# A change to a kernel

A Trainium2 kernel in raw Bass. Each change is traced through the code before it is run; then its result is given, and at the end why.

## The inputs

From the reference program:

~~~python
kernel_name = 'mk_hybrid_d1_jaxref_r8_2d2a67'
~~~

The reference program's inputs, by name, type and shape:

~~~text
L0_attn_a_q: float32 [16, 512, 128]
L0_attn_a_Wq: float32 [128, 128]
L0_attn_a_Wk: float32 [128, 128]
L0_attn_a_Wv: float32 [128, 128]
L0_attn_a_Wo: float32 [128, 128]
L0_attn_a_gamma: float32 [16]
L0_attn_b_norm_weight: float32 [128]
L0_attn_b_Lambda_re: float32 [32]
L0_attn_b_Lambda_im: float32 [32]
L0_attn_b_log_step: float32 [32]
L0_attn_b_B_re: float32 [32, 128]
L0_attn_b_B_im: float32 [32, 128]
L0_attn_b_C_re: float32 [128, 32]
L0_attn_b_C_im: float32 [128, 32]
L0_attn_b_D: float32 [128]
L0_ffn_ln_w: float32 [128]
L0_ffn_ln_b: float32 [128]
L0_ffn_Wqkv: float32 [1536, 128]
L0_ffn_Wout_l: float32 [128, 512]
L0_ffn_rt_q: float32 [1, 128]
L0_ffn_rt_kv: float32 [1, 128]
L0_ffn_gamma: float32 [128]
L0_ffn_Wq: float32 [512, 128]
L0_ffn_Wkv: float32 [1024, 128]
L0_ffn_Wout_h: float32 [128, 512]
L0_ffn_null_kv: float32 [2, 8, 64]
L0_ffn_null_q: float32 [128]
~~~

## The kernel

This version passes the check below. Parts that the changes do not touch are left out, as marked.

~~~python
from contextlib import ExitStack
import numpy as np
import concourse.bass as bass
from concourse import mybir
F32 = mybir.dt.float32
BF16 = mybir.dt.bfloat16
F32R = mybir.dt.float32r
ALU = mybir.AluOpType
ACT = mybir.ActivationFunctionType
AX = mybir.AxisListType.X
P = 128
B, S, E = 16, 512, 128
NT = S // P
T = B * NT
BANK = 512
RH, RD = 16, 8
HEADS = [(u % 4) * 4 + u // 4 for u in range(RH)]
RCOLS = sum(P * (t + 1) for t in range(NT))
RDIAG = [P * t for t in range(NT)]
RREST = [0, 2 * BANK - P, 2 * BANK, BANK]
H, DH, W = 8, 64, 64
HP = H // 2
NQ, NKV = 64, 128
ITERS = 50
FETCH = 9.0 / 8.0
UNITS = 2 * NT
HU = H // 2
# ... lines 28 to 34 left out
def host_constants():
    f = np.float32
    c = {}
    c["ident"] = np.eye(P, dtype=f)
    ns = np.zeros((P, 2, 2 * RH), f)
    for p in range(P):
        for o in range(2):
            ns[p, o, RH * o + p % RH] = 1
    c["norm_sel"] = ns.reshape(P, -1)
# ... lines 44 to 50 stand in the diff
    rows[:2 * B, 1] = k
    rows[:2 * B, 2] = k + 1
    rows[B:2 * B, 3] = 1
    c["router_rows"] = rows
    sg = np.zeros((P, 2), f)
    for g in range(4):
# ... lines 57 to 60 left out
def wait(e, sem, v):
    if isinstance(v, int) and v <= 0:
        return
    e.wait_ge(sem, v)
# ... lines 65 to 72 left out
class Semaphores:
    def __init__(self, nc, K, kind):
        self.nc, self.K, self.kind = nc, K, kind
        self.old, self.sems = K["stale"], []
    def __call__(self, name):
        name = self.kind + name
        if name not in self.K["sems"]:
            self.K["sems"][name] = self.K["ctx"].enter_context(self.nc.semaphore(name))
# ... lines 81 to 89 left out
        self.e, self.sem, self.n = e, sem, 0
# ... lines 91 to 94 left out
def stage_rbf(nc, K, A):
    with ExitStack() as ctx:
        sb = lambda n, s, d=F32: ctx.enter_context(nc.sbuf_tensor("r_" + n, s, d))
        ps = lambda n, s, d=F32: ctx.enter_context(nc.psum_tensor("r_" + n, s, d))
        sem = Semaphores(nc, K, "r_")
# ... lines 100 to 102 left out
        RING = 5
# ... lines 104 to 113 left out
        pr = sb("pr", [P, RING, 2, RCOLS])
        ot = sb("ot", [P, S])
# ... lines 116 to 155 left out
        s_mv = sem("mv")
        s_pv = sem("pv")
        s_ot = sem("ot")
# ... lines 159 to 161 left out
        s_nb = sem("nb")
# ... lines 163 to 173 left out
        NORMS = 6 * RD
        ROWS = NORMS + 6
# ... lines 176 to 204 left out
        def _(sp):
            x_d = A["x"].rearrange("(t p) d -> p t d", p=P)
            for q in range(len(XQ) - 1):
                t = slice(XQ[q], XQ[q + 1])
                if q == 1:
                    sp.wait_ge(s_one, 1)
                    for o in range(2):
                        at = NORMS + 3 * (1 - o)
# ... lines 213 to 282 left out
                        mm = nc.tensor.transpose(bank[:, j * P:(j + 1) * P], z[:, j, :], K["ident"][:])
# ... lines 284 to 351 left out
            def output(b, last):
                pe.wait_ge(s_ot, b + 1)
                pe.wait_ge(*left_by(last, 4))
                wait(pe, s_xa, b)
                for j in range(NT):
                    mm = nc.tensor.matmul(misc[:, j * P:(j + 1) * P], ot[:, j * P:(j + 1) * P], K["wo"][:],
                                          start=True, stop=True)
                mm.then_inc(s_wo, 1)
# ... lines 360 to 434 left out
            def exps(n, cols, src, ready, done):
                act.wait_ge(ready, n + 1)
                nc.scalar.activation(pr[:, n % RING, :, cols], src, ACT.Exp).then_inc(done, 1)
# ... lines 438 to 474 left out
            def scaled(tiles, k):
                link(nc.vector.tensor_scalar(rstd[:, tiles], K["mv"][:, tiles, 1], 1e-5, None, ALU.add))
                dve.wait_ge(s_sd, k)
                link(nc.vector.reciprocal(rstd[:, tiles], rstd[:, tiles]))
# ... lines 479 to 549 left out
            nc.vector.scalar_tensor_tensor(nbias[:, REST], K["mv"][:, REST, 0], -1.0, rstd[:, REST],
                                           ALU.mult, ALU.mult).then_inc(s_nb, 1)
# ... lines 552 to 583 left out
def stage_light(nc, K, tag, C=None):
    with ExitStack() as ctx:
        sb = lambda n, s, d=F32: ctx.enter_context(nc.sbuf_tensor(tag + "l_" + n, s, d))
        ps = lambda n, s, d=F32: ctx.enter_context(nc.psum_tensor(tag + "l_" + n, s, d))
        sem = Semaphores(nc, K, "l_")
        PW = P + W
# ... lines 590 to 593 left out
        qt = sb("qt", [P, 2, HP, S])
        kt = sb("kt", [P, 2, HP, S])
        vv = sb("vv", [P, 2, NT, 2, 2, 2, DH])
        vs = sb("vs", [P, 2, NT, 2, 2, DH])
        nb = sb("nb", [P, 2, HU])
        sums = sb("sums", [P, 2, HU])
        rs = sb("rs", [P, 2, HU])
        p = sb("p", [P, 2, HU, PW])
        pn = sb("pn", [P, 2, HU * PW])
        pt = sb("pt", [P, 2, HU * PW])
        late = sb("late", [P, 2, 2 * P])
        ot = sb("ot", [P, 2, HP, P])
# ... lines 606 to 612 left out
        SCALE = float(DH) ** -0.5
        s_i = sem("i")
        s_z = sem("z")
        s_xp = sem("xp")
# ... lines 617 to 622 left out
        s_nb = sem("nb")
        s_ex = sem("ex")
        s_rs = sem("rs")
        s_nm = sem("nm")
        s_t = sem("t")
        s_pt = sem("pt")
# ... lines 629 to 655 left out
        TURN_AT = NT - 2
# ... lines 657 to 674 left out
        def place(n):
            return n // UNITS, n // UNITS % 2, n % UNITS
# ... lines 677 to 731 left out
                    mm = nc.tensor.transpose(at[:, j * P:(j + 1) * P], z[:, j, :], K["ident"][:])
# ... lines 733 to 771 left out
                    nc.tensor.transpose(tp[:, k * P:(k + 1) * P], pn[:, u % 2, k * P:(k + 1) * P], K["ident"][:])
# ... lines 773 to 810 left out
            def output(t, chunks):
                if t < 0:
                    return
                if chunks[0] == 0:
                    pe.wait_ge(s_oe, 2 * t + 2)
                for c in chunks:
                    mm = nc.tensor.matmul(xa[:, 1, XO:XO + P], ot[:, t % 2, c, :], K["wout_l"][:, c * P:(c + 1) * P],
                                          start=(c == 0), stop=(c == HP - 1))
                if chunks[-1] == HP - 1:
                    mm.then_inc(s_w, 1)
# ... lines 821 to 882 left out
            def places():
                pe.wait_ge(s_tk, LASTK + 1)
                pe.wait_ge(s_pe, USES * B)
                for j in range(NT):
                    mm = nc.tensor.transpose(pj[:, j * R2:(j + 1) * R2], some[:, j * P:(j + 1) * P],
                                             K["ident"][0:R2, 0:R2])
                mm.then_inc(s_tt, 1)
# ... lines 890 to 918 left out
            def exps(n, heads):
                u = n % UNITS
                if heads[0] == 0:
                    act.wait_ge(s_nb, n + 1)
                    wait(act, s_nm, n - 1)
                for k in heads:
                    ins = nc.scalar.activation(p[:, u % 2, k, :], sm[:, u % 2, k // 2, k % 2 * PW:(k % 2 + 1) * PW],
                                               ACT.Exp, bias=nb[:, u % 2, k:k + 1], accum_out=sums[:, u % 2, k:k + 1])
                if heads[-1] == HU - 1:
                    ins.then_inc(s_ex, 1)
# ... lines 929 to 1022 left out
        def _(dve):
            def maxima(n):
                b, par, u = place(n)
                dve.wait_ge(s_sm, n + 1)
                wait(dve, s_ex, n - 1)
                nc.vector.tensor_reduce(nb[:, u % 2, :], sm[:, u % 2, :, 0:2 * PW].rearrange("p a (k c) -> p a k c", k=2),
                                        AX, ALU.max, negate=True).then_inc(s_nb, 1)
            def reciprocals(n):
                b, par, u = place(n)
                dve.wait_ge(s_ex, n + 1)
                wait(dve, s_nm, n - 1)
                nc.vector.reciprocal(rs[:, u % 2, :], sums[:, u % 2, :]).then_inc(s_rs, 1)
# ... lines 1035 to 1052 left out
            def residual(t):
                dve.wait_ge(s_w, t + 1)
                nc.vector.tensor_tensor(K["x"][:, t, :], K["x"][:, t, :], xa[:, 1, XO:XO + P], ALU.add).then_inc(s_la, 1)
# ... lines 1056 to 1180 left out
            def rows(b):
# ... lines 1182 to 1206 left out
                link(nc.vector.tensor_tensor(vy[:], K["mv"][:, :, 1], K["rstd"][:], ALU.mult))
# ... lines 1208 to 1290 left out
        def _(pool):
            def scaled(b):
                wait(pool, s_xp, b)
                t = bass.ds(b * NT, NT)
                nc.gpsimd.tensor_tensor(z[:], K["y"][:, t, :],
                                        K["r2"][:, t].unsqueeze(2).broadcast_to([P, NT, P]), ALU.mult).then_inc(s_z, 1)
            def split(b):
# ... lines 1298 to 1302 left out
                nc.gpsimd.tensor_tensor(xl[:, par, :], xt[:], xh[:, par, :], ALU.subtract).then_inc(s_xs, 1)
            def normalise(n):
                u = n % UNITS
                pool.wait_ge(s_rs, n + 1)
                wait(pool, s_t, n - 1)
                r = rs[:, u % 2, :].unsqueeze(2)
                for cols, at in ((slice(0, P), 0), (slice(P, PW), HU * P)):
                    w = cols.stop - cols.start
                    ins = nc.gpsimd.tensor_tensor(pn[:, u % 2, at:at + HU * w].rearrange("p (k c) -> p k c", k=HU),
                                                  p[:, u % 2, :, cols], r.broadcast_to([P, HU, w]), ALU.mult)
                ins.then_inc(s_nm, 1)
            if C:
                nc.gpsimd.memset(K["rtz"][:], 0.0).then_inc(s_rt, 1)
                pool.wait_ge(s_rt, 1)
                nc.gpsimd.tensor_copy(K["rtz"][:, 0:(2 * B + 1) * B].rearrange("p (b c) -> p b c", b=B)[:, :, 0:2 * B:B],
                                      K["rt"][:].unsqueeze(1).broadcast_to([P, B, 2])).then_inc(s_rt, 1)
                pool.wait_ge(s_y, 1)
# ... lines 1320 to 1323 left out
            nc.gpsimd.memset(none[:], -1e9 / DH).then_inc(s_i, 1)
            if C:
                pool.wait_ge(s_y, 2)
# ... lines 1327 to 1330 left out
            for t in range(T):
# ... lines 1332 to 1335 left out
                    split(t // NT + 2)
                if t % NT == 1 and t // NT + 2 < B:
                    scaled(t // NT + 2)
        work.close()
        sem.end()
def stage_heavy(nc, K, tag, stats, out=None):
# ... lines 1342 to 1348 stand in the diff
        yh = sb("yh", [P, 2, NT, P], F32R)
# ... lines 1350 to 1377 stand in the diff
        p_q = sem("pq")
        p_k = sem("pk")
        p_v = sem("pv")
        a_q = sem("aq")
        a_k = sem("ak")
        a_v = sem("av")
        p_r = sem("pr")
# ... lines 1385 to 1390 stand in the diff
        p_o = sem("po")
        a_ot = sem("aot")
        p_h = sem("ph")
        v_h = sem("vh")
        p_x = sem("px")
        v_x = sem("vx")
        v_s = sem("vs")
        s_out = sem("out")
# ... lines 1399 to 1652 stand in the diff
    with ExitStack() as ctx:
        sb = lambda n, s, d=F32: ctx.enter_context(nc.sbuf_tensor("s_" + n, s, d))
        ps = lambda n, s, d=F32: ctx.enter_context(nc.psum_tensor("s_" + n, s, d))
        sem = Semaphores(nc, K, "s_")
        N = B // 2
        UT = 3
# ... lines 1659 to 1661 left out
        nm = sb("nm", [P, T])
# ... lines 1663 to 1677 left out
        st6 = sb("st6", [P, 2 * NT, 6])
# ... lines 1679 to 1697 left out
        s_y = sem("y")
# ... lines 1699 to 1718 left out
        def _(dve):
# ... lines 1720 to 1722 left out
            v.tensor_scalar(nm[:], K["mv"][:, :, 0], -1.0, None, ALU.mult)
            dve.wait_ge(s_a, 1)
            link(v.reciprocal(K["rstd"][:], K["rstd"][:]))
            link(v.tensor_tensor(vy[:], K["mv"][:, :, 1], K["rstd"][:], ALU.mult))
# ... lines 1727 to 1743 left out
                v.tensor_tensor(t1[:], xx[:, 0, :], C["cc"][:], ALU.mult)
                v.tensor_tensor(t2[:], xx[:, 1, :], C["ss"][:], ALU.mult).then_inc(s_r, 1)
            def scan(q):
                dve.wait_ge(s_w, q + 1)
                v.tensor_tensor_scan(wo[:], C["dec"][:], wi[:], 0.0, ALU.mult, ALU.add).then_inc(s_s, 1)
            def back(q):
                dve.wait_ge(s_s, q + 1)
                wait(dve, s_y, q - 1)
                v.tensor_tensor(v1[:, q % 2], wo[:], C["cc"][:], ALU.mult)
                v.tensor_tensor(v2[:, q % 2], wo[:], C["ss"][:], ALU.mult).then_inc(s_v, 1)
            def residual(q):
                dve.wait_ge(s_y, q + 1)
                dve.wait_ge(s_h, q + 1)
                xb = K["x"][:, tiles(q), :]
                v.tensor_tensor(xb, xb, yy[:].rearrange("p e (j d) -> p (e j) d", j=NT), ALU.add).then_inc(s_o, 1)
            def statistics(q):
                dve.wait_ge(s_o, q + 1)
                for j in range(2 * NT):
                    ins = v.bn_stats(st6[:, j, :], K["x"][:, 2 * q * NT + j, :])
                ins.then_inc(s_st, 1)
                dve.wait_ge(s_st, 2 * q + 1)
                for j in range(2 * NT):
                    ins = v.bn_aggr(K["mv"][:, 2 * q * NT + j, :], st6[:, j, :])
                ins.then_inc(s_st, 1)
                dve.wait_ge(s_st, 2 * q + 2)
                v.tensor_scalar(K["rstd"][:, tiles(q)], K["mv"][:, tiles(q), 1], 1e-5, None, ALU.add).then_inc(s_e, 1)
            def scales(q):
                dve.wait_ge(s_q, q + 1)
                v.reciprocal(K["rstd"][:, tiles(q)], K["rstd"][:, tiles(q)]).then_inc(s_n, 1)
                dve.wait_ge(s_n, 2 * q + 1)
                v.scalar_tensor_tensor(y0[:, tiles(q)], K["mv"][:, tiles(q), 0], -1.0, K["rstd"][:, tiles(q)],
                                       ALU.mult, ALU.mult).then_inc(s_n, 1)
# ... lines 1776 to 1793 left out
            link(v.tensor_tensor(vy[:], K["mv"][:, :, 1], K["rstd"][:], ALU.mult))
# ... lines 1795 to 1804 left out
        def _(act):
# ... lines 1806 to 1813 left out
            def rows(q):
# ... lines 1815 to 1830 left out
            def result(q):
                act.wait_ge(s_n, 2 * q + 2)
                for j in range(2 * NT if q + 1 < N else NT):
                    t = 2 * NT * q + j
                    ins = a(K["y"][:, t, :], K["x"][:, t, :], ACT.Identity, scale=K["rstd"][:, t:t + 1],
                            bias=y0[:, t:t + 1])
# ... lines 1837 to 1856 left out
        def _(pool):
# ... lines 1858 to 1867 left out
            for q in range(N):
                pool.wait_ge(s_r, q + 1)
                wait(pool, s_s, q)
                nc.gpsimd.tensor_tensor(wi[:], t1[:], t2[:], ALU.add).then_inc(s_w, 1)
# ... lines 1872 to 1874 left out
        def _(pe):
            nc.tensor.transpose(xx[:, 0, 0:P], C["bb"][:], K["ident"][:]).then_inc(s_b, 1)
            def turn(q):
                pe.wait_ge(s_un, q + 1)
                if q < SHARED:
                    pe.wait_ge(s_unv, q + 1)
                wait(pe, s_te, q)
                for e in range(2):
                    for j in range(NT):
                        mm = nc.tensor.transpose(tp[:, e, j * P:(j + 1) * P], un[:, q % 2, NT * e + j, :], K["ident"][:])
                mm.then_inc(s_t, 1)
# ... lines 1886 to 1895 left out
            def outputs(q):
                pe.wait_ge(s_v, q + 1)
                wait(pe, s_o, q)
                for w, g in ((v1, C["g1"]), (v2, C["g2"])):
                    for j in range(NT):
                        for e in range(2):
                            r, at = slice(64 * e, 64 * e + 64), slice(j * P, (j + 1) * P)
                            nc.tensor.matmul(yy[:, e, at], w[r, q % 2, at], g[r, :], start=w is v1 and j == 0, stop=False,
                                             skip_group_check=True)
                for j in range(NT):
                    for e in range(2):
                        at = slice(j * P, (j + 1) * P)
                        mm = nc.tensor.matmul(yy[:, e, at], ut[:, q % UT, e, at], C["dd"][:], start=False,
                                              stop=j == NT - 1, skip_group_check=True)
                mm.then_inc(s_y, 1)
# ... lines 1911 to 1939 left out
def program(nc, A, out):
    with ExitStack() as ctx:
        sb = lambda n, s, d=F32: ctx.enter_context(nc.sbuf_tensor("k_" + n, s, d))
        K = {"x": sb("x", [P, T, E]), "mv": sb("mv", [P, T, 2]), "ctx": ctx, "sems": {}, "stale": []}
        loads = []
        def load(name, src, shape, where=sb):
            K[name] = where(name, shape)
            loads.append((K[name][:], src))
        for n in ("iota", "count", "router_rows", "ssm_sign"):
            load(n, A["c_" + n], [P, A["c_" + n].shape[1]])
        for n in ("wout_l", "wq_h", "wk_h", "wv_h", "wout_h"):
            load(n, A[n], [P, H * DH])
        load("rt", A["rt"], [P, 2])
# ... lines 1953 to 1960 stand in the diff
            load(n, A[n], [P, E])
        for n in ("rstd", "r2", "rc"):
            K[n] = sb(n, [P, T])
        for n in ("na", "smax", "m", "sum", "lns"):
            K[n] = sb(n, [2 * B, 1])
        for n in ("srow", "shift"):
            K[n] = sb(n, [2 * B, S])
        K["place_d"] = nc.dram_tensor("place_rows", [B, S], F32, kind="Internal").ap()
        K["place"] = sb("place", [P, NT, 2 * B])
# ... lines 1970 to 1986 left out
        C = {n: sb("c_" + n, [P, 1]) for n in ("dt", "mag", "th", "n", "sin", "cos", "t", "lr", "li", "den",
# ... lines 1988 to 2004 left out
def lay_out(inp):
# ... lines 2006 to 2015 left out
    def f(n):
        return a["L0_ffn_" + n]
# ... lines 2018 to 2020 left out
    r["wout_l"] = chunks(f("Wout_l").T)
    r["wq_h"] = f("Wq").T
    kv = f("Wkv").reshape(H, 2, DH, E)
    r["wk_h"] = kv[:, 0].reshape(H * DH, E).T
    r["wv_h"] = kv[:, 1].reshape(H * DH, E).T
    r["wout_h"] = chunks(f("Wout_h").T)
# ... lines 2027 to 2034 stand in the diff
        r[n.replace("Lambda", "lam")] = four(*[d(n)] * 4)
    r["ssm_d"], r["norm_w"] = d("D").reshape(P, 1), d("norm_weight").reshape(P, 1)
    br, bi, cr, ci = d("B_re"), d("B_im"), d("C_re").T, d("C_im").T
    r["b_x1"], r["b_x2"] = four(br, bi, bi, br), four(bi, br, br, bi)
    r["c_x1"], r["c_x2"] = four(cr, ci, cr, ci), four(ci, cr, ci, cr)
# ... lines 2040 to 2053 left out
~~~

## The check

Each version is built for the chip and then run in the instruction-level simulator with its race detector on. The run must end, and the outputs must be finite and agree with the reference within bounds. A version can fail by a data race, a semaphore race, a deadlock, NaN or inf, wrong values, a read of memory that it has not written, or a refusal by the build. The simulator fills memory that was never written with NaN and refuses most reads of bytes that still belong to an earlier tile.

## Change 1, to the kernel above

~~~diff
--- before.py
+++ after.py
@@ -44,7 +44,7 @@
     c["later_key"] = (np.arange(P)[:, None] > np.arange(P)[None, :]).astype(f)
     c["iota"] = np.concatenate([np.tile(np.arange(NQ + 1, dtype=f), (P, 1)),
                                 np.tile(np.arange(NKV, dtype=f), (P, 1))], 1)
-    c["count"] = np.arange(P, dtype=f).reshape(P, 1)
+    c["count"] = (np.arange(P) % NQ).astype(f).reshape(P, 1)
     rows = np.zeros((P, 4), f)
     k = np.array([NQ] * B + [NKV] * B, np.float64)
     rows[:2 * B, 0] = -np.log(np.minimum(k * FETCH, S).astype(f))
@@ -1342,7 +1342,8 @@
     with ExitStack() as ctx:
         sb = lambda n, s, d=F32: ctx.enter_context(nc.sbuf_tensor(tag + "h_" + n, s, d))
         sem = Semaphores(nc, K, "h_")
-        GC = NQ + 1 + NKV
+        M = B // 2
+        GC = NQ + NKV
         K1 = NKV + 1
         GW = 256
         yb = sb("yb", [P, NT, P])
@@ -1350,28 +1351,31 @@
         yl = sb("yl", [P, 2, NT, P], F32R)
         g = sb("g", [P, 2, NT, GW], F32R)
         gx = sb("gx", [P, 2, GC])
-        rows = sb("rows", [NQ + 1, B, S])
-        gt = sb("gt", [NQ + 1, 2, S])
-        qp = sb("qp", [P, 2, H, NQ])
-        kt = sb("kt", [P, 2, HP, K1])
-        vv = sb("vv", [P, 2, H, DH])
-        mx = sb("mx", [P, 2, HP])
+        rows = sb("rows", [P, M, S])
+        gt = sb("gt", [P, S])
+        qt = sb("qt", [P, HP, 2, NQ])
+        kt = sb("kt", [P, HP, 2, K1])
+        vv = sb("vv", [P, 2, 2, H, DH])
         nb = sb("nb", [P, 2, HP])
         sums = sb("sums", [P, 2, HP])
         rs = sb("rs", [P, 2, HP])
         pr = sb("pr", [P, 2, HP, K1])
         pt = sb("pt", [P, 2, HP, 2, NQ])
-        pz = sb("pz", [HP, 2, 2, HP, NQ])
-        ot = sb("ot", [P, 2, HP, NQ])
-        hv = sb("hv", [NQ + 1, 2, E])
-        st6 = sb("st6", [P, NT, 6])
-        W_ = ctx.enter_context(nc.psum_tensor(tag + "h_ps", [P, 2, 4, BANK], F32))
+        pz = sb("pz", [HP, 2, 2, NQ])
+        ot = sb("ot", [P, HP, 2, NQ])
+        nvw = sb("nvw", [HP, 2, E])
+        hv = sb("hv", [P, E])
+        st6 = sb("st6", [P, 2 * NT, 6])
+        W_ = ctx.enter_context(nc.psum_tensor(tag + "h_ps", [P, 8, BANK], F32))
+        GB, XB, KB, TB, QB = 0, 1, 3, 5, 7
         s_pl = [sem(f"pl{q}") for q in range(4)]
-        s_i = sem("i")
         s_iv = sem("iv")
         s_y = sem("y")
         s_yb = sem("yb")
+        s_nx = sem("nx")
         s_g = sem("g")
+        p_w = sem("pw")
+        v_w = sem("vw")
         p_g = sem("pg")
         a_x = sem("ax")
         v_t = sem("vt")
@@ -1385,6 +1389,7 @@
         v_m = sem("vm")
         a_e = sem("ae")
         v_r = sem("vr")
+        s_nm = sem("nm")
         p_n = sem("pn")
         a_p = sem("ap")
         v_p = sem("vp")
@@ -1399,254 +1404,318 @@
         SCALE = float(DH) ** -0.5
         work = ctx.enter_context(ExitStack())
         block = work.enter_context(nc.Block())
+        def pair(m):
+            return slice(2 * NT * m, 2 * NT * (m + 1))
         @block.sync
         def _(sp):
+            place = K["place_d"].rearrange("(i h) s -> h i s", h=2)
             for q in range(4):
-                n = B // 4
-                sp.dma_start(rows[:, n * q:n * (q + 1), :],
-                             K["place_d"][n * q:n * (q + 1), :].partition_broadcast(NQ + 1)).then_inc(s_pl[q], 16)
+                n = M // 4
+                for h in range(2):
+                    sp.dma_start(rows[64 * h:64 * h + 64, n * q:n * (q + 1), :],
+                                 place[h, n * q:n * (q + 1), :].partition_broadcast(64)).then_inc(s_pl[q], 16)
             sem.clear(sp)
             if out is not None:
                 o_d = out.rearrange("(t p) d -> p t d", p=P)
-                for b in range(B):
-                    t = slice(NT * b, NT * (b + 1))
-                    sp.wait_ge(v_x, b + 1)
-                    sp.dma_start(o_d[:, t, :], K["x"][:, t, :]).then_inc(s_out, 16)
-                sp.wait_ge(s_out, 16 * B)
+                for m in range(M):
+                    sp.wait_ge(v_x, m + 1)
+                    sp.dma_start(o_d[:, pair(m), :], K["x"][:, pair(m), :]).then_inc(s_out, 16)
+                sp.wait_ge(s_out, 16 * M)
             for q in range(4):
-                sp.wait_ge(s_pl[q], 16)
+                sp.wait_ge(s_pl[q], 32)
         @block.tensor
         def _(pe):
-            def gather(b, e):
-                pe.wait_ge(s_y, b + 1)
-                pe.wait_ge(s_g, b + 1)
-                wait(pe, a_e, b - 1)
+            def null_rows():
+                for cc in range(2):
+                    for c in (cc, cc + 2):
+                        mm = nc.tensor.matmul(W_[0:HP, QB, cc * E:(cc + 1) * E], K["null_v"][:, HP * c:HP * (c + 1)],
+                                              K["wout_h"][:, c * E:(c + 1) * E], start=c < 2, stop=c >= 2)
+                mm.then_inc(p_w, 1)
+            def gather(m):
+                wait(pe, a_x, m)
+                wait(pe, v_p, m - 1)
+                for h in range(2):
+                    pe.wait_ge(s_y, 2 * m + h + 1)
+                    pe.wait_ge(s_g, 2 * m + h + 1)
+                    at = W_[:, GB, h * GW:(h + 1) * GW]
+                    for j in range(NT):
+                        nc.tensor.matmul(at, yl[:, h, j, :], g[:, h, j, :], start=(j == 0), stop=False)
+                        mm = nc.tensor.matmul(at, yh[:, h, j, :], g[:, h, j, :], start=False, stop=(j == NT - 1))
+                    mm.then_inc(p_g, 1)
+            def queries(m):
+                pe.wait_ge(a_x, m + 1)
+                if m == 0:
+                    pe.wait_ge(v_w, 1)
+                wait(pe, a_ot, m - 1)
+                for c in range(HP):
+                    mm = nc.tensor.matmul(W_[:, QB, c * P:(c + 1) * P], K["wq_h"][:, c * P:(c + 1) * P],
+                                          gx[:, :, 0:NQ], start=True, stop=True)
+                mm.then_inc(p_q, 1)
+            def keys(m):
+                wait(pe, a_e, 2 * m - 1)
+                for c in range(HP):
+                    mm = nc.tensor.matmul(W_[:, KB + c // 2, c % 2 * 2 * NKV:(c % 2 + 1) * 2 * NKV],
+                                          K["wk_h"][:, c * P:(c + 1) * P], gx[:, :, NQ:], start=True, stop=True)
+                    if c % 2:
+                        mm.then_inc(p_k, 1)
+            def contents(m):
+                wait(pe, v_x, m - 1)
+                for h in range(2):
+                    nc.tensor.matmul(W_[:, XB + h, :], gx[:, h, NQ:], K["wv_h"][:], start=True,
+                                     stop=True).then_inc(p_v, 1)
+            def scores(m):
+                if m == 0:
+                    pe.wait_ge(s_iv, 1)
+                pe.wait_ge(a_q, m + 1)
+                pe.wait_ge(a_k, 2 * m + 2)
+                for h in range(2):
+                    if h:
+                        wait(pe, a_p, 2 * m)
+                    for c2 in range(2):
+                        for e in range(2):
+                            for cc in range(2):
+                                r, c = slice(64 * e, 64 * e + 64), 2 * c2 + cc
+                                mm = nc.tensor.matmul(W_[64 * cc:64 * cc + 64, (KB, TB)[h] + e, c2 * K1:(c2 + 1) * K1],
+                                                      qt[r, c, h, :], kt[r, c, h, :], start=True, stop=True)
+                    mm.then_inc(p_r, 1)
+            def turn(m):
+                wait(pe, v_p, m)
+                pe.wait_ge(a_e, 2 * m + 2)
+                for h in range(2):
+                    pe.wait_ge(s_nm, 2 * m + h + 1)
+                    nc.tensor.transpose(W_[0:HP, GB, h * P:(h + 1) * P], pr[:, h, :, NKV], K["ident"][:])
+                    for s in range(HP):
+                        mm = nc.tensor.transpose(W_[:, TB + h, s * P:(s + 1) * P], pr[:, h, s, 0:NKV], K["ident"][:])
+                    mm.then_inc(p_n, 1)
+            def values(m):
+                pe.wait_ge(a_v, 2 * m + 2)
+                if m + 1 < M:
+                    pe.wait_ge(a_q, m + 2)
+                for h in range(2):
+                    pe.wait_ge(a_p, 2 * m + h + 1)
+                    for c in range(HP):
+                        for e in range(2):
+                            at = h * HP * NQ + c * NQ
+                            mm = nc.tensor.matmul(W_[64 * e:64 * e + 64, QB, at:at + NQ], vv[:, m % 2, h, 2 * c + e, :],
+                                                  pt[:, h, 2 * e + c // 2, c % 2, :], start=True, stop=True)
+                mm.then_inc(p_o, 1)
+            def output(m):
+                pe.wait_ge(a_ot, m + 1)
+                pe.wait_ge(v_p, m + 1)
+                pe.wait_ge(a_v, min(2 * m + 3, B))
+                for c in range(HP):
+                    nc.tensor.matmul(W_[:, XB, 0:E], ot[:, c].rearrange("p h q -> p (h q)"),
+                                     K["wout_h"][:, c * E:(c + 1) * E], start=(c == 0), stop=False)
+                for cc in range(2):
+                    mm = nc.tensor.matmul(W_[:, XB, 0:E], pz[:, cc].rearrange("p h q -> p (h q)"), nvw[:, cc, :],
+                                          start=False, stop=cc == 1)
+                mm.then_inc(p_h, 1)
+            def scatter(m):
+                pe.wait_ge(v_h, m + 1)
+                pe.wait_ge(v_t, m + 1)
+                pe.wait_ge(a_v, min(2 * m + 4, B))
                 for j in range(NT):
-                    nc.tensor.matmul(W_[:, e, 1, 0:GW], yl[:, e, j, :], g[:, e, j, :], start=(j == 0), stop=False)
-                    mm = nc.tensor.matmul(W_[:, e, 1, 0:GW], yh[:, e, j, :], g[:, e, j, :],
-                                          start=False, stop=(j == NT - 1))
-                mm.then_inc(p_g, 1)
-            def project(b, e):
-                pe.wait_ge(a_x, b + 1)
-                for c in range(HP):
-                    mm = nc.tensor.matmul(W_[:, e, 2, c * NQ:(c + 1) * NQ], K["wq_h"][:, c * P:(c + 1) * P],
-                                          gx[:, e, 0:NQ], start=True, stop=True)
-                mm.then_inc(p_q, 1)
-                for c in range(HP):
-                    mm = nc.tensor.matmul(W_[:, e, 0, c * P:(c + 1) * P], K["wk_h"][:, c * P:(c + 1) * P],
-                                          gx[:, e, NQ + 1:], start=True, stop=True)
-                mm.then_inc(p_k, 1)
-                wait(pe, v_h, b - 1)
-                nc.tensor.matmul(W_[:, e, 3, :], gx[:, e, NQ + 1:], K["wv_h"][:], start=True, stop=True).then_inc(p_v, 1)
-            def scores(b, e):
-                if b < 2:
-                    pe.wait_ge(s_i, b + 1)
-                    pe.wait_ge(s_iv, 1)
-                pe.wait_ge(a_q, b + 1)
-                pe.wait_ge(a_k, b + 1)
-                for c in range(HP):
-                    mm = nc.tensor.matmul(W_[:, e, c // 2, c % 2 * K1:(c % 2 + 1) * K1],
-                                          qp[:, e, 2 * c:2 * c + 2, :].rearrange("p h q -> p (h q)"), kt[:, e, c, :],
-                                          start=True, stop=True)
-                mm.then_inc(p_r, 1)
-            def turn(b, e):
-                pe.wait_ge(v_r, 2 * b + 2)
-                pe.wait_ge(a_v, b + 1)
-                wait(pe, v_x, b - 1)
-                nc.tensor.transpose(W_[0:HP, e, 3, 0:P], pr[:, e, :, NKV], K["ident"][:])
-                for c in range(HP):
-                    mm = nc.tensor.transpose(W_[:, e, 2, c * P:(c + 1) * P], pr[:, e, c, 0:NKV], K["ident"][:])
-                mm.then_inc(p_n, 1)
-            def values(b, e):
-                at = lambda o, c0, c1: W_[64 * o:64 * o + 64, e, 0, c0 * NQ:c1 * NQ]
-                pe.wait_ge(a_p, b + 1)
-                for c in range(HP):
-                    for o in range(2):
-                        nc.tensor.matmul(at(o, c, c + 1), vv[:, e, 2 * c + o, :], pt[:, e, c, o, :], start=c == 0,
-                                         stop=False, skip_group_check=True)
-                pe.wait_ge(v_p, b + 1)
-                for o in range(2):
-                    mm = nc.tensor.matmul(at(o, 0, HP), K["null_v"][0:HP, o * DH:(o + 1) * DH],
-                                          pz[:, e, o].rearrange("p c q -> p (c q)"), start=False, stop=True,
-                                          skip_group_check=True)
-                mm.then_inc(p_o, 1)
-            def output(b, e):
-                pe.wait_ge(a_ot, b + 1)
-                for c in range(HP):
-                    mm = nc.tensor.matmul(W_[0:NQ, e, 3, 0:E], ot[:, e, c, :], K["wout_h"][:, c * E:(c + 1) * E],
-                                          start=(c == 0), stop=(c == HP - 1))
-                mm.then_inc(p_h, 1)
-            def scatter(b, e):
-                pe.wait_ge(v_h, b + 1)
-                pe.wait_ge(v_t, b + 1)
-                pe.wait_ge(a_q, min(b + 3, B))
-                for j in range(NT):
-                    mm = nc.tensor.matmul(W_[:, e, 2, j * P:(j + 1) * P], gt[:, e, j * P:(j + 1) * P], hv[:, e, :],
-                                          start=True, stop=True)
+                    for h in range(2):
+                        r = slice(64 * h, 64 * h + 64)
+                        mm = nc.tensor.matmul(W_[:, XB + h, j * P:(j + 1) * P], gt[r, j * P:(j + 1) * P], hv[r, :],
+                                              start=True, stop=True)
                 mm.then_inc(p_x, 1)
-            for n in range(B + 2):
-                e = n % 2
-                if n < B:
-                    gather(n, e)
+            null_rows()
+            for n in range(M + 2):
+                if n < M:
+                    gather(n)
                 if n >= 2:
-                    output(n - 2, e)
-                if n < B:
-                    project(n, e)
-                if n >= 2:
-                    scatter(n - 2, e)
-                if 1 <= n <= B:
-                    turn(n - 1, 1 - e)
-                if n < B:
-                    scores(n, e)
-                if 1 <= n <= B:
-                    values(n - 1, 1 - e)
+                    scatter(n - 2)
+                if n < M:
+                    queries(n)
+                    keys(n)
+                if 1 <= n <= M:
+                    turn(n - 1)
+                if n < M:
+                    contents(n)
+                if 1 <= n <= M:
+                    values(n - 1)
+                if n < M:
+                    scores(n)
+                if 1 <= n <= M:
+                    output(n - 1)
         @block.scalar
         def _(act):
-            def tokens(b, e):
-                act.wait_ge(p_g, b + 1)
-                wait(act, p_v, b - 1)
-                nc.scalar.activation(gx[:, e, :], W_[:, e, 1, 0:GC], ACT.Copy,
+            def tokens(m):
+                act.wait_ge(p_g, 2 * m + 2)
+                wait(act, p_v, 2 * m)
+                nc.scalar.activation(gx[:], W_[:, GB, :].rearrange("p (h c) -> p h c", h=2)[:, :, 0:GC], ACT.Copy,
                                      scale=K["gam_h"][:, 0:1]).then_inc(a_x, 1)
-            def queries(b, e):
-                if b < 2:
-                    act.wait_ge(s_i, b + 1)
-                act.wait_ge(p_q, b + 1)
-                v = W_[:, e, 2, 0:HP * NQ].rearrange("p (c q) -> p c q", c=HP)
-                q = qp[:, e].rearrange("p (c o) q -> p c o q", o=2)
-                nc.scalar.activation(q[0:64, :, 0, :], v[0:64], ACT.Copy)
-                nc.scalar.activation(q[64:P, :, 1, :], v[64:P], ACT.Copy).then_inc(a_q, 1)
-            def keys(b, e):
-                act.wait_ge(p_k, b + 1)
-                nc.scalar.activation(kt[:, e, :, 0:NKV], W_[:, e, 0, :].rearrange("p (c k) -> p c k", c=HP),
-                                     ACT.Copy).then_inc(a_k, 1)
-            def contents(b, e):
-                act.wait_ge(p_v, b + 1)
-                nc.scalar.activation(vv[:, e], W_[:, e, 3, :].rearrange("p (h d) -> p h d", h=H), ACT.Copy).then_inc(a_v, 1)
-            def exps(b, e):
-                act.wait_ge(v_m, 2 * b + 2)
-                for c in range(HP):
-                    ins = nc.scalar.activation(pr[:, e, c, :], W_[:, e, c // 2, c % 2 * K1:(c % 2 + 1) * K1], ACT.Exp,
-                                               bias=nb[:, e, c:c + 1], scale=SCALE, accum_out=sums[:, e, c:c + 1])
-                ins.then_inc(a_e, 1)
-            def turned(b, e):
-                act.wait_ge(p_n, b + 1)
-                nc.scalar.activation(pt[:, e].rearrange("p c o q -> p (c o q)"), W_[:, e, 2, :], ACT.Copy).then_inc(a_p, 1)
-            def values(b, e):
-                act.wait_ge(p_o, b + 1)
-                nc.scalar.activation(ot[:, e], W_[:, e, 0, 0:HP * NQ].rearrange("p (c q) -> p c q", c=HP),
-                                     ACT.Copy).then_inc(a_ot, 1)
-            for n in range(B + 1):
-                e = n % 2
-                if n < B:
-                    tokens(n, e)
-                    queries(n, e)
-                    keys(n, e)
-                    contents(n, e)
+            def queries(m):
+                act.wait_ge(p_q, m + 1)
+                wait(act, p_r, 2 * m)
+                nc.scalar.activation(qt[:].rearrange("p c h q -> p (c h q)"), W_[:, QB, :], ACT.Copy,
+                                     scale=SCALE).then_inc(a_q, 1)
+            def keys(m):
+                for k in range(2):
+                    act.wait_ge(p_k, 2 * m + k + 1)
+                    nc.scalar.activation(kt[:, 2 * k:2 * k + 2, :, 0:NKV],
+                                         W_[:, KB + k, :].rearrange("p (c h k) -> p c h k", c=2, h=2),
+                                         ACT.Copy).then_inc(a_k, 1)
+            def contents(m):
+                wait(act, p_o, m - 1)
+                for h in range(2):
+                    act.wait_ge(p_v, 2 * m + h + 1)
+                    nc.scalar.activation(vv[:, m % 2, h], W_[:, XB + h, :].rearrange("p (h d) -> p h d", h=H),
+                                         ACT.Copy).then_inc(a_v, 1)
+            def exps(m, h, slots):
+                if slots[0] == 0:
+                    act.wait_ge(v_m, 2 * m + h + 1)
+                    wait(act, p_n, 2 * (m - 1) + h + 1)
+                for s in slots:
+                    ins = nc.scalar.activation(pr[:, h, s, :], W_[:, (KB, TB)[h] + s // 2, s % 2 * K1:(s % 2 + 1) * K1],
+                                               ACT.Exp, bias=nb[:, h, s:s + 1], accum_out=sums[:, h, s:s + 1])
+                if slots[-1] == HP - 1:
+                    ins.then_inc(a_e, 1)
+            def turned(m):
+                wait(act, p_o, m)
+                for h in range(2):
+                    act.wait_ge(p_n, 2 * m + h + 1)
+                    nc.scalar.activation(pt[:, h].rearrange("p s c q -> p (s c q)"), W_[:, TB + h, :],
+                                         ACT.Copy).then_inc(a_p, 1)
+            def values(m):
+                act.wait_ge(p_o, m + 1)
+                wait(act, p_h, m)
+                nc.scalar.activation(ot[:].rearrange("p c h q -> p h c q"),
+                                     W_[:, QB, :].rearrange("p (h c q) -> p h c q", h=2, c=HP), ACT.Copy).then_inc(a_ot, 1)
+            for n in range(M + 1):
                 if n >= 1:
-                    turned(n - 1, 1 - e)
-                    values(n - 1, 1 - e)
-                if n < B:
-                    exps(n, e)
+                    exps(n - 1, 0, (0, 1, 2, 3))
+                    exps(n - 1, 1, (0, 1))
+                if n < M:
+                    tokens(n)
+                if n >= 1:
+                    exps(n - 1, 1, (2, 3))
+                if n < M:
+                    queries(n)
+                    keys(n)
+                if n >= 1:
+                    turned(n - 1)
+                if n < M:
+                    contents(n)
+                if n >= 1:
+                    values(n - 1)
             if stats:
                 nc.scalar.preload_act_table_set("sqrt_and_others")
         @block.gpsimd
         def _(pool):
-            def scaled(b, e):
+            def scaled(b):
+                h = b % 2
                 t = slice(NT * b, NT * (b + 1))
                 nc.gpsimd.tensor_tensor(yb[:], K["y"][:, t, :], K["rc"][:, t].unsqueeze(2).broadcast_to([P, NT, P]),
                                         ALU.mult).then_inc(s_yb, 1)
                 pool.wait_ge(s_yb, 2 * b + 1)
                 wait(pool, p_g, b - 1)
-                nc.gpsimd.tensor_copy(yh[:, e], yb[:]).then_inc(s_yb, 1)
+                nc.gpsimd.tensor_copy(yh[:, h], yb[:]).then_inc(s_yb, 1)
                 pool.wait_ge(s_yb, 2 * b + 2)
-                nc.gpsimd.tensor_tensor(yl[:, e], yb[:], yh[:, e], ALU.subtract).then_inc(s_y, 1)
+                nc.gpsimd.tensor_tensor(yl[:, h], yb[:], yh[:, h], ALU.subtract).then_inc(s_y, 1)
                 pool.wait_ge(s_y, b + 1)
-            scaled(0, 0)
-            nc.gpsimd.memset(qp[:, 0], 0.0).then_inc(s_i, 1)
-            scaled(1, 1)
-            nc.gpsimd.memset(qp[:, 1], 0.0).then_inc(s_i, 1)
-            for b in range(2, B):
-                scaled(b, b % 2)
+            def normalise(m, h):
+                pool.wait_ge(v_r, 2 * m + h + 1)
+                nc.gpsimd.tensor_tensor(pr[:, h], pr[:, h], rs[:, h].unsqueeze(2).broadcast_to([P, HP, K1]),
+                                        ALU.mult).then_inc(s_nm, 1)
+            def null_query(m):
+                xp = K["x"][:, pair(m), :]
+                nc.gpsimd.tensor_tensor(xp, xp, K["null_q"][:].unsqueeze(1).broadcast_to([P, 2 * NT, P]),
+                                        ALU.add).then_inc(s_nx, 1)
+            scaled(0)
+            scaled(1)
+            for n in range(M + 1):
+                if n >= 1:
+                    normalise(n - 1, 0)
+                if n + 1 < M:
+                    scaled(2 * n + 2)
+                if n >= 1:
+                    normalise(n - 1, 1)
+                if n + 1 < M:
+                    scaled(2 * n + 3)
+                if n >= 1:
+                    null_query(n - 1)
         @block.vector
         def _(dve):
-            def onehots(b, e):
+            def onehots(b):
                 wait(dve, p_g, b - 1)
                 place = lambda r: K["place"][:, :, r:r + 1]
-                nc.vector.tensor_tensor(g[:, e, :, 0:NQ + 1],
-                                        K["iota"][:, 0:NQ + 1].unsqueeze(1).broadcast_to([P, NT, NQ + 1]),
-                                        place(b).broadcast_to([P, NT, NQ + 1]), ALU.is_equal)
-                nc.vector.tensor_tensor(g[:, e, :, NQ + 1:GC],
+                nc.vector.tensor_tensor(g[:, b % 2, :, 0:NQ],
+                                        K["iota"][:, 0:NQ].unsqueeze(1).broadcast_to([P, NT, NQ]),
+                                        place(b).broadcast_to([P, NT, NQ]), ALU.is_equal)
+                nc.vector.tensor_tensor(g[:, b % 2, :, NQ:GC],
                                         K["iota"][:, NQ + 1:].unsqueeze(1).broadcast_to([P, NT, NKV]),
                                         place(b + B).broadcast_to([P, NT, NKV]), ALU.is_equal).then_inc(s_g, 1)
-            def places(b, e):
-                if b % 4 == 0:
-                    dve.wait_ge(s_pl[b // 4], 16)
-                wait(dve, p_x, b - 1)
-                nc.vector.tensor_scalar(gt[:, e, :], rows[:, b, :], K["count"][0:NQ + 1, 0:1], None,
-                                        ALU.is_equal).then_inc(v_t, 1)
-            def maxima(b, e):
-                dve.wait_ge(p_r, b + 1)
-                nc.vector.tensor_reduce(mx[:, e].rearrange("p (a k) -> p a k", a=2),
-                                        W_[:, e, 0:2, 0:2 * K1].rearrange("p a (k c) -> p a k c", k=2),
-                                        AX, ALU.max).then_inc(v_m, 1)
-                dve.wait_ge(v_m, 2 * b + 1)
-                nc.vector.tensor_scalar(nb[:, e], mx[:, e], -SCALE, None, ALU.mult).then_inc(v_m, 1)
-            def normalise(b, e):
-                dve.wait_ge(a_e, b + 1)
-                nc.vector.reciprocal(rs[:, e], sums[:, e]).then_inc(v_r, 1)
-                dve.wait_ge(v_r, 2 * b + 1)
-                nc.vector.tensor_tensor(pr[:, e], pr[:, e], rs[:, e].unsqueeze(2).broadcast_to([P, HP, K1]),
-                                        ALU.mult).then_inc(v_r, 1)
-            def nulls(b, e):
-                dve.wait_ge(p_n, b + 1)
-                nc.vector.tensor_tensor(pz[:, e],
-                                        W_[0:HP, e, 3, 0:P].rearrange("p (o q) -> p o q", o=2).unsqueeze(2)
-                                        .broadcast_to([HP, 2, HP, NQ]),
-                                        K["ident"][0:HP, 0:HP].unsqueeze(1).unsqueeze(3).broadcast_to([HP, 2, HP, NQ]),
-                                        ALU.mult).then_inc(v_p, 1)
-            def heavy(b, e):
-                dve.wait_ge(p_h, b + 1)
-                nc.vector.tensor_copy(hv[0:NQ, e, :], W_[0:NQ, e, 3, 0:E]).then_inc(v_h, 1)
-            def residual(b, e):
-                dve.wait_ge(p_x, b + 1)
-                xb = K["x"][:, NT * b:NT * (b + 1), :]
-                nc.vector.tensor_tensor(xb, xb, W_[:, e, 2, :].rearrange("p (j d) -> p j d", j=NT), ALU.add).then_inc(v_x, 1)
-            def statistics(b):
-                dve.wait_ge(v_x, b + 1)
-                for j in range(NT):
-                    ins = nc.vector.bn_stats(st6[:, j, :], K["x"][:, NT * b + j, :])
+            def places(m):
+                if m % 2 == 0:
+                    dve.wait_ge(s_pl[m // 2], 32)
+                wait(dve, p_x, m)
+                nc.vector.tensor_scalar(gt[:], rows[:, m, :], K["count"][:, 0:1], None, ALU.is_equal).then_inc(v_t, 1)
+            def maxima(m, h):
+                dve.wait_ge(p_r, 2 * m + h + 1)
+                at = (KB, TB)[h]
+                nc.vector.tensor_reduce(nb[:, h].rearrange("p (a k) -> p a k", a=2),
+                                        W_[:, at:at + 2, 0:2 * K1].rearrange("p a (k c) -> p a k c", k=2),
+                                        AX, ALU.max, negate=True).then_inc(v_m, 1)
+            def reciprocals(m, h):
+                dve.wait_ge(a_e, 2 * m + h + 1)
+                nc.vector.reciprocal(rs[:, h], sums[:, h]).then_inc(v_r, 1)
+            def nulls(m):
+                dve.wait_ge(p_n, 2 * m + 2)
+                wait(dve, p_h, m)
+                nc.vector.tensor_copy(pz[:].rearrange("p c h q -> p h c q"),
+                                      W_[0:HP, GB, 0:2 * P].rearrange("p (h c q) -> p h c q", h=2, c=2)).then_inc(v_p, 1)
+            def heavy(m):
+                dve.wait_ge(p_h, m + 1)
+                wait(dve, p_x, m)
+                nc.vector.tensor_tensor(hv[:], W_[:, XB, 0:E], K["null_q"][:], ALU.subtract).then_inc(v_h, 1)
+            def residual(m):
+                dve.wait_ge(p_x, m + 1)
+                dve.wait_ge(s_nx, m + 1)
+                xp = K["x"][:, pair(m), :]
+                nc.vector.tensor_tensor(xp, xp, W_[:, XB:XB + 2, :].rearrange("p h (j d) -> p (h j) d", j=NT),
+                                        ALU.add).then_inc(v_x, 1)
+            def statistics(m):
+                dve.wait_ge(v_x, m + 1)
+                for j in range(2 * NT):
+                    ins = nc.vector.bn_stats(st6[:, j, :], K["x"][:, 2 * NT * m + j, :])
                 ins.then_inc(v_s, 1)
-                dve.wait_ge(v_s, 2 * b + 1)
-                for j in range(NT):
-                    ins = nc.vector.bn_aggr(K["mv"][:, NT * b + j, :], st6[:, j, :])
+                dve.wait_ge(v_s, 2 * m + 1)
+                for j in range(2 * NT):
+                    ins = nc.vector.bn_aggr(K["mv"][:, 2 * NT * m + j, :], st6[:, j, :])
                 ins.then_inc(v_s, 1)
             for e in range(2):
                 nc.vector.tensor_scalar(g[:, e, :, GC:], K["ident"][:, 0:GW - GC].unsqueeze(1)
                                         .broadcast_to([P, NT, GW - GC]), 0.0, None, ALU.mult)
-            onehots(0, 0)
-            onehots(1, 1)
-            for e in range(2):
-                nc.vector.tensor_copy(kt[:, e, :, NKV:], K["null_k"][:].unsqueeze(2))
-                ins = nc.vector.tensor_copy(hv[NQ:NQ + 1, e, :], K["null_q"][:])
+            onehots(0)
+            onehots(1)
+            dve.wait_ge(p_w, 1)
+            nc.vector.tensor_copy(nvw[:].rearrange("p c d -> p (c d)"), W_[0:HP, QB, 0:2 * E]).then_inc(v_w, 1)
+            for h in range(2):
+                ins = nc.vector.tensor_copy(kt[:, :, h, NKV:], K["null_k"][:].unsqueeze(2))
             ins.then_inc(s_iv, 1)
-            for n in range(B + 3):
-                e = n % 2
-                if 0 <= n - 2 < B:
-                    heavy(n - 2, e)
-                if 0 <= n - 1 < B:
-                    normalise(n - 1, 1 - e)
-                if 0 <= n - 3 < B and stats:
-                    statistics(n - 3)
-                if n + 2 < B:
-                    onehots(n + 2, e)
-                if 0 <= n - 2 < B:
-                    residual(n - 2, e)
-                if 0 <= n - 1 < B:
-                    nulls(n - 1, 1 - e)
-                if n < B:
-                    maxima(n, e)
-                if 0 <= n - 1 < B:
-                    places(n - 1, 1 - e)
+            for n in range(M + 2):
+                if n >= 2:
+                    heavy(n - 2)
+                if 1 <= n <= M:
+                    reciprocals(n - 1, 0)
+                if n + 1 < M:
+                    onehots(2 * n + 2)
+                if 1 <= n <= M:
+                    reciprocals(n - 1, 1)
+                if n >= 2:
+                    residual(n - 2)
+                if n + 1 < M:
+                    onehots(2 * n + 3)
+                if n >= 2 and stats:
+                    statistics(n - 2)
+                if 1 <= n <= M:
+                    places(n - 1)
+                    nulls(n - 1)
+                if n < M:
+                    maxima(n, 0)
+                    maxima(n, 1)
         work.close()
         sem.end()
 def stage_ssm(nc, K, C):
@@ -1953,8 +2022,8 @@
         for n in ("ln_w", "ln_b", "gam_h"):
             load(n, A[n], [P, 1])
         load("null_k", A["null_k"], [P, HP])
-        load("null_v", A["null_v"], [HP, 2 * DH])
-        load("null_q", A["null_q"], [1, E])
+        load("null_v", A["null_v"], [P, HP * HP])
+        load("null_q", A["null_q"].partition_broadcast(P), [P, E])
         for n in ("lam_re", "lam_im", "log_step", "ssm_d", "norm_w"):
             load(n, A[n], [P, 1])
         for n in ("b_x1", "b_x2", "c_x1", "c_x2"):
@@ -2027,8 +2096,13 @@
     r["rt"] = np.concatenate([f("rt_q"), f("rt_kv")]).T
     r["ln_w"], r["ln_b"], r["gam_h"] = (f(n).reshape(E, 1) for n in ("ln_w", "ln_b", "gamma"))
     r["null_k"] = f("null_kv")[0].reshape(HP, P).T
-    r["null_v"] = f("null_kv")[1].reshape(HP, 2 * DH)
-    r["null_q"] = f("null_q").reshape(1, E)
+    nv = f("null_kv")[1].reshape(HP, 2, DH)
+    r["null_v"] = np.zeros((2, DH, HP, HP), nv.dtype)
+    for c in range(HP):
+        for e in range(2):
+            r["null_v"][e, :, c, 2 * e + c // 2] = nv[c, e]
+    r["null_v"] = r["null_v"].reshape(P, HP * HP)
+    r["null_q"] = f("null_q").reshape(E)
     d = lambda n: a["L0_attn_b_" + n]
     four = lambda *v: np.concatenate(v).reshape(P, -1)
     for n in ("Lambda_re", "Lambda_im", "log_step"):
~~~

### Trace

1. Hunks in order.
- `c["count"]` becomes p % 64.
- `stage_heavy` buffers are re-shaped for pairs of batches: `M = 8`, `GC = 192`, `rows [P,8,512]`, `gt`, `qt`, `kt`, `vv`, `pz`, `nvw`, `hv`. `W_` becomes eight banks: GB 0, XB 1-2, KB 3-4, TB 5-6, QB 7.
- Semaphores `nx`, `pw`, `vw`, `nm` are added and `i` goes.
- All five engine programs are rewritten.
- `null_v` becomes [P,16] and `null_q` [P,128]; `lay_out` builds them.

2. Host data. With `count` = p % 64, a place of 64 (unselected) matches no row of `gt`. Is the null query lost? Pool adds `null_q` to every token of `x`, and `heavy` writes `W_ - null_q` into `hv`, so selected tokens cancel it. Closed. Whether another stage reads `count` lies in left-out lines.
`null_v[e,:,c,2e+c//2] = nv[c,e]` with `wout_h` chunk c gives `nvw[slot, cc]` for slot 2e+c//2, where c in (cc, cc+2) each fill their own slots. Scores put head (c,e) on partitions 64cc, bank +e, column c2*129, which is the same slot 2e+c2. `pz[s,cc,h,q]` times `nvw[s,cc]` sums exactly the null terms.

3. Space. `rows` drops from 32768 to 16384 bytes per partition, `gt` 4096 to 2048, `qp` 4096 to `qt` 2048, `pz` 4096 to 1024. `vv` grows 4096, `nvw` adds 1024. The sum shrinks. PSUM stays eight full banks.

4. Place DMAs. `rows[64h:64h+64, 2q:2q+2, :]` takes `place[h, 2q:2q+2]`, i.e. batches 2i+h. Two DMAs add 16 each, and `places` waits 32 at m = 0, 2, 4, 6. The Trainium skill's DMA page warns that shared counts mislead below the full sum; here only the full 32 is used. Closed.

5. GB. `gather(m)` waits `a_x` m and `v_p` m-1. For m=2: tokens(1) has read, and nulls(0) has read. `turn(0)` writes GB after gather(1): `queries(1)` on PE waited `a_x` 2, so tokens(1) has read. `turn(m)` waits `v_p` m. The two gather groups in one bank run one after the other, so the second `start` clears no open sum.

6. QB. `null_rows` is copied before `queries(0)` by `v_w` 1. `queries(1)` overwrites what ACT queries(0) read: scores(0) waited `a_q` 1. `values(0)` waits `a_q` 2; `queries(2)` waits `a_ot` 1. For m=7, scores(7) waited `a_q` 8 and output(6) waited `a_ot` 7. Closed.

7. KB and TB. `keys(1)` waits `a_e` 1, so exps(0,0) is through both KB banks. scores(1) h=0 waits `a_k` 4; h=1 waits `a_p` 2, so both TB banks have been copied. turn(0) waits `a_e` 2 before writing TB. Do row tiles collide? Row half e writes bank +e, and in `scatter` row half h writes XB+h. The Trainium skill's PSUM page forbids different row tiles in one bank at once; distinct banks satisfy it.

8. XB. Does contents(1) overwrite what ACT contents(0) still reads? It has no direct `a_v` wait. But PE has passed `queries(1)` on `a_x` 2, and tokens(1) follows contents(0) on ACT, whose queue is strict FIFO. Closed. output(0) waits `a_v` 3 (bank 1 copied), scatter(0) waits `a_v` 4 and `v_h` 1, contents(2) waits `v_x` 1.
Last trip: at n=8 scatter(6) fills XB, there is no contents(8), and output(7) writes XB. It lacks a `v_x` wait. It waits `v_p` 8; nulls(7) comes after residual(6) in DVE's n=8 order, so residual(6) has read both banks. Closed by `pe.wait_ge(v_p, m + 1)`.

9. SBUF reuse.
- `gx`: tokens(m) waits `p_v` 2m, after all projections.
- `qt`, `kt`: ACT queries(m) waits `p_r` 2m.
- `vv[m%2]`: contents waits `p_o` m-1.
- `pt`: `p_o` m. `ot`, `pz`: `p_h` m. `hv`, `gt`: `p_x` m.
- `pr`, `sums`: exps(m,h) waits `p_n` 2(m-1)+h+1, which follows `s_nm` and `v_r`.
- `rs`: reciprocals(m,h) waits for `a_e`, which followed that same `p_n`.
- `nb`: maxima(m,h) waits `p_r`; scores(m) follows turn(m-1), which waited `a_e` 2m.
- `g`, `yh`, `yl`: reuse waits `p_g` b-1, and gather gives 2m+h+1.
- `x`: null_query(m) then residual(m) on `s_nx` m+1; stores follow `v_x`.
`kt`'s last column is covered by `s_iv` 1, and `nvw` by `v_w`.

10. Deadlock, n=1. Exps(0,*) need `v_m` 1, 2, which DVE gives in n=0 after onehots(3) (`p_g` 2). tokens(1) needs `p_g` 4: gather(1) needs `s_g` 4 and `s_y` 4, both issued in n=0 by DVE and Pool. `turn(0)` needs `s_nm` 2: normalise(0,1) stands behind scaled(4), needing `p_g` 3, already given. reciprocals(0,1) stands behind onehots(4), same. values(0) needs `a_p` 2, with turned(0) after keys(1), whose `p_k` 4 precedes turn on PE. scores(1) needs only `a_q` 2, `a_k` 4, `a_p` 2. output(0) needs `a_ot` 1 and `v_p` 1; nulls(0) needs `p_n` 2.
Middle, n=2: heavy(0) needs `p_h` 1; exps(1,1) tail needs tokens(2), `p_g` 6, where onehots(5) is from n=1. residual(0) needs `p_x` 1: scatter(0) needs `v_h` 1, `v_t` 1, `a_v` 4, all given. No cycle.
End: scatter(6) `a_v` min(16,16); scatter(7) at n=9 needs `v_h` 8 from heavy(7), which needs `p_h` 8 from n=8. places(7) needs `p_x` 7, given by scatter(6). Stores total 16*8.

11. Operands. Queries stream `gx[:, :, 0:NQ]` ([P,2,64]) to 128 flat columns, keys [P,2,128] to 256. Element counts agree; whether the builder also compares dimension by dimension is not something the Trainium skill says. Four-dimensional patterns suffice for the ACT and DVE copies. Pool touches only SBUF (`x`, `null_q`, `pr`, `rs`). `heavy` takes one PSUM input. `SCALE` now multiplies queries, so both ordinary and null keys are scaled, and `negate=True` bias matches. K=4 matmuls start at partition 0 and accumulate after the full ones without a new `start`.

12. Weighing. No fault was found in values, ordering or counts. The riskiest new access is output(7) writing XB after scatter(6), closed by the `v_p` wait behind residual(6). Residual doubt rests on the unflattened moving operand and on unseen readers of `count`. The forecast is that the version passes.

Verdict before the run: it passes the check (chance of passing: 83 in 100).

### Result

The version passed the check. It also gave the right result on a Trainium2 chip.

## Why change 1 passed

A near version failed with a data race:

~~~text
PsumBankConflict: PSUM bank conflict (core 0): PE WRITE(f1h_ps) and the earlier Activation READ(f1h_ps) both use PSUM bank 5, partitions 0-31, and nothing orders them: the earlier instruction is Activation instruction #1597 and engine PE is only synchronized with Activation instructions through #1595.
Prior Instruction I-21082 : ACT Activation out=[dt.float32@f1h_pr_set+645:[[1032, 128], [1, 129]], dt.float32@f1h_sums_set+5:[[8, 128], [1, 1]]] in=[dt.float32@f1h_ps_set+2689:[[4096, 128], [1, 129]], dt.float32@f1h_nb_set+5:[[8, 128], [1, 1]], 1, 0] func=ActivationFunctionType.Exp 
[cut]
~~~

From that version to this one:

~~~diff
--- before.py
+++ after.py
@@ -1481,4 +1481,5 @@
             def turn(m):
                 wait(pe, v_p, m)
+                pe.wait_ge(a_e, 2 * m + 2)
                 for h in range(2):
                     pe.wait_ge(s_nm, 2 * m + h + 1)
~~~

The easiest place to break is bank 5 (`TB`) in `turn`. For h=1, `scores` puts slots 0 and 1 in bank 5 and slots 2 and 3 in bank 6. `turn` writes its h=0 transposes into `TB + 0`, bank 5 again. Its `s_nm` 2m+1 wait reaches back only to `a_e` 2m+1, the end of the h=0 exponentials. The line `pe.wait_ge(a_e, 2 * m + 2)` covers the h=1 ones.

The near version lacks just that line. Its Activation #1597 reads offset 2689 = 5·512+129 and writes `pr` at 645 = 516+129: h=1, slot 1, bank 5. PE was synchronized through #1595, which fits slot 3 of h=0. The PE instruction is cut from the message; it is likely the h=0 transpose.

The trip is likely the last, m=7. For m<7, `queries(m + 1)` waits for `tokens(m + 1)`, which ACT issues after `exps(m, 1, (0, 1))`; at n=8 there is no such call. `turn(7)` then has only `s_nm` 15, hence `a_e` 15.

The deciding rule is the Trainium skill's PSUM page: two engines may not access one bank and quadrant at once. The message applies it. The near version on the chip is not run; the passing version gave the right result there.

The trace in hindsight. Step 7 decided the risky place: "turn(0) waits `a_e` 2 before writing TB" is the wait whose removal fails. It worked only the first trip, where `a_x` 2 already covers the bank 5 readers; m=7, where the line is needed, was not worked for this bank. Step 12 ranked output(7) as the riskiest access, and its `v_p` closure does hold. The pass settles step 11's doubt about the unflattened `gx` operand and, for this check, step 2's about unseen readers of `count`, which rested on left-out lines.

To carry over. When a PSUM bank is reused between two halves of one trip, check the first half's writes against the second half's readers, and repeat the check on the last trip, where a neighbouring stage that supplied the order may no longer be issued.
